# A change to a kernel

A Trainium2 kernel in Tile. Each change is traced through the code before it is run; then its result is given, and at the end why.

## The reference

~~~python
import numpy as np
import jax
import jax.numpy as jnp
def _softmax(x, axis=-1):
    return jax.nn.softmax(x, axis=axis)
def _gelu(x):
    return jax.nn.gelu(x, approximate=True)
def _silu(x):
    return jax.nn.silu(x)
def _sigmoid(x):
    return jax.nn.sigmoid(x)
def _layernorm(x, axis=-1, eps=1e-5):
    m = jnp.mean(x, axis=axis, keepdims=True)
    v = jnp.var(x, axis=axis, keepdims=True)
    return (x - m) / jnp.sqrt(v + eps)
def _scatter_add(tgt, idx, src, axis=0):
    return tgt.at[idx].add(src)
def _segment_sum(src, seg, n):
    return jax.ops.segment_sum(src, seg, n)
kernel_name = 'mk_adj_resnorm_d2_adj_256_4917a7'
def setup_inputs(seed: int = 0):
    np.random.seed(seed)
    _w = jnp.asarray
    def _rec_inputs():
        import jax
        import jax.numpy as jnp
        _gk = jax.random.key(seed)
        x = -0.0002928 + 1 * jax.random.normal(jax.random.fold_in(_gk, 1), (8, 2048, 256), jnp.float32)
        _a = jax.random.bernoulli(jax.random.fold_in(_gk, 2), 0.00390625, (2048, 2048))
        _a = jnp.logical_or(_a, jnp.swapaxes(_a, -1, -2))
        _a = jnp.logical_or(_a, jnp.eye(2048, dtype=bool))
        adj = _a.astype(jnp.int32)
        return x, adj
    x, adj = _rec_inputs()
    def _L0_gnn_setup():
        import jax, jax.numpy as jnp
        import numpy as np
        ALPHA = 0.2
        NEG_INF = -1000000000000.0
        key = jax.random.key(seed)
        k1, k2, k3, k4, k5 = jax.random.split(key, 5)
        B, N, C_in, C_out = (8, 2048, 256, 256)
        inp = jax.random.normal(k1, (B, N, C_in), dtype=jnp.float32)
        adj = jax.random.randint(k2, (N, N), 0, 2, dtype=jnp.int32)
        limit = 1.414 * np.sqrt(6.0 / (C_in + C_out))
        W1 = jax.random.uniform(k3, (C_in, C_out), jnp.float32, -limit, limit)
        W2 = jax.random.uniform(k4, (C_in, C_out), jnp.float32, -limit, limit)
        W3 = jax.random.uniform(k5, (C_in, C_out), jnp.float32, -limit, limit)
        return {'inp': inp, 'adj': adj, 'W1': W1, 'W2': W2, 'W3': W3}
    _L0_gnn_all = _L0_gnn_setup()
    _L0_gnn_in = {k: v for k, v in _L0_gnn_all.items() if k in ('W1', 'W2', 'W3', )}
    del _L0_gnn_all
    def _L1_gnn_setup():
        import jax, jax.numpy as jnp
        import numpy as np
        IN_DIM = 256
        OUT_DIM = 64
        NUM_HEADS = 4
        ALPHA = 0.2
        NEG_INF = -9000000000000000.0
        key = jax.random.key(seed)
        k1, k2, k3, k4 = jax.random.split(key, 4)
        B, N = (4, 2048)
        h = jax.random.normal(k1, (B, N, IN_DIM), dtype=jnp.float32)
        adj = jax.random.randint(k2, (N, N), 0, 2, dtype=jnp.int32)
        W = jax.random.normal(k3, (IN_DIM, NUM_HEADS * OUT_DIM), dtype=jnp.float32) * (1.0 / np.sqrt(IN_DIM))
        a = jax.random.normal(k4, (2 * OUT_DIM,), dtype=jnp.float32) * (1.0 / np.sqrt(2 * OUT_DIM))
        return {'h': h, 'adj': adj, 'W': W, 'a': a}
    _L1_gnn_all = _L1_gnn_setup()
    _L1_gnn_in = {k: v for k, v in _L1_gnn_all.items() if k in ('W', 'a', )}
    del _L1_gnn_all
    return {
        "x": x,
        "adj": adj,
        "L0_gnn_W1": _L0_gnn_in["W1"],
        "L0_gnn_W2": _L0_gnn_in["W2"],
        "L0_gnn_W3": _L0_gnn_in["W3"],
        "L1_gnn_W": _L1_gnn_in["W"],
        "L1_gnn_a": _L1_gnn_in["a"],
    }
def reference(x, adj, L0_gnn_W1, L0_gnn_W2, L0_gnn_W3, L1_gnn_W, L1_gnn_a):
    import jax
    import jax.numpy as jnp
    def _L0_gnn_ref(inp, adj, W1, W2, W3):
        import jax, jax.numpy as jnp
        import numpy as np
        ALPHA = 0.2
        NEG_INF = -1000000000000.0
        h1 = jnp.einsum('bnc,cd->bnd', inp, W1)
        h2 = jnp.einsum('bnc,cd->bnd', inp, W2)
        h3 = jnp.einsum('bnc,cd->bnd', inp, W3)
        e = jnp.einsum('bnd,bmd->bnm', h1, h2)
        e = jax.nn.leaky_relu(e, ALPHA)
        e = jnp.where(adj[None, :, :] > 0, e, NEG_INF)
        attention = jax.nn.softmax(e, axis=-1)
        h_prime = jnp.einsum('bnm,bmd->bnd', attention, h3)
        return jax.nn.relu(h_prime)
    def _L1_gnn_ref(h, adj, W, a):
        import jax, jax.numpy as jnp
        import numpy as np
        IN_DIM = 256
        OUT_DIM = 64
        NUM_HEADS = 4
        ALPHA = 0.2
        NEG_INF = -9000000000000000.0
        B, N, _ = h.shape
        H, D = (NUM_HEADS, OUT_DIM)
        q = (h @ W).reshape(B, N, H, D)
        a_src, a_dst = (a[:D], a[D:])
        e_src = jnp.einsum('bnhd,d->bnh', q, a_src)
        e_dst = jnp.einsum('bnhd,d->bnh', q, a_dst)
        e = e_src[:, :, None, :] + e_dst[:, None, :, :]
        e = jnp.where(e >= 0, e, ALPHA * e)
        mask = (adj > 0)[None, :, :, None]
        e = jnp.where(mask, e, NEG_INF)
        attn = jax.nn.softmax(e, axis=2)
        h_prime = jnp.einsum('bijh,bjhd->bihd', attn, q)
        return jax.nn.elu(h_prime.reshape(B, N, H * D))
    x = _layernorm(x + _L0_gnn_ref(x, adj, L0_gnn_W1, L0_gnn_W2, L0_gnn_W3), axis=-1)
    x = _layernorm(x + _L1_gnn_ref(x, adj, L1_gnn_W, L1_gnn_a), axis=-1)
    return x
_drawn_inputs = setup_inputs
def setup_inputs(seed=0):
    import zlib
    import numpy as np
    out = dict(_drawn_inputs(seed))
    spreads = {}
    factors = {}
    for name, (base, spread) in spreads.items():
        noise = np.random.default_rng([zlib.crc32(name.encode()), seed]).standard_normal(out[name].shape)
        drawn = base * np.exp(spread * noise) if base else spread * noise
        out[name] = jnp.asarray(drawn.astype(out[name].dtype))
    for name, factor in factors.items():
        out[name] = (out[name] * factor).astype(out[name].dtype)
    return out
~~~

## The kernel

This version passes the check below. Parts that the changes do not touch are left out, as marked.

~~~python
import math
from collections import deque
from contextlib import ExitStack
import concourse.bass as bass
import concourse.tile as tile
from concourse import mybir
from concourse.bass import ts
from concourse.masks import make_identity
from concourse._compat import with_exitstack
F32 = mybir.dt.float32
BF16 = mybir.dt.bfloat16
I32 = mybir.dt.int32
I16 = mybir.dt.int16
I8 = mybir.dt.int8
AF = mybir.ActivationFunctionType
ALU = mybir.AluOpType
AX = mybir.AxisListType
PSUM = bass.MemoryType.PSUM
AT = bass.IndirectOffsetOnAxis
P = 128
ALPHA = 0.2
EPS = 1e-5
H = 4
D = 64
MASKED = -127.0
DOWN = 2.0**-60
UP = 2.0**60
LOWEST = -3.0e38
SLOTS = (38, 24, 23, 21, 20, 19, 19, 18, 17, 17, 16, 15, 15, 14, 13, 12)
CHUNK = 2
RING = 16
LEAD = 5
LATE = 6
SHARE = 5
FAR = float(2**16)
class Weights:
    def __init__(self, nc, const, tmp, ps_tile, w1, w2, w3, wq, a, C, tag):
        KC = C // P
        self.ident = const.tile([P, P], F32, tag="ident", name=f"{tag}ident")
        make_identity(nc, self.ident)
        self.mhalf = const.tile([P, 1], F32, tag="mhalf", name=f"{tag}mhalf")
        nc.gpsimd.memset(self.mhalf, -0.5)
        self.roots = const.tile([P, 2], F32, tag="roots", name=f"{tag}roots")
        nc.gpsimd.memset(self.roots[:, 0:1], EPS)
        nc.gpsimd.memset(self.roots[:, 1:2], -math.log(2.0) / 3.0)
        self.w3 = const.tile([P, KC, C], F32, tag="w3", name=f"{tag}w3_sb")
        self.wqs = const.tile([P, KC, C + 2 * H], F32, tag="wqs", name=f"{tag}wqs")
        self.A = const.tile([P, KC, C], F32, tag="A", name=f"{tag}A")
        a_bc = const.tile([P, 2 * D], F32, tag="a_bc", name=f"{tag}a_bc")
        w12 = tmp.tile([P, 2, KC, C], F32, tag="t", name=f"{tag}w12")
        for t, src in ((w12[:, 0], w1), (w12[:, 1], w2), (self.w3, w3)):
            nc.scalar.dma_start(t, src.rearrange("(k p) d -> p k d", p=P))
        nc.scalar.dma_start(self.wqs[:, :, :C], wq.rearrange("(k p) d -> p k d", p=P))
        nc.scalar.dma_start(a_bc, a.rearrange("(o d) -> o d", o=1).to_broadcast([P, 2 * D]))
        self.given = w12, a_bc
        self.of = nc, tmp, ps_tile, C, tag
    def products(self):
        nc, tmp, ps_tile, C, tag = self.of
        w12, a_bc = self.given
        KC = C // P
        wT = tmp.tile([P, 2, KC, C], F32, tag="t", name=f"{tag}wT")
        for i in range(2):
            pt = ps_tile(f"{tag}ps_w{i}")
            ptv = pt[:, : KC * C].rearrange("p (k d) -> p k d", k=KC)
            for kd in range(KC):
                for kc in range(KC):
                    nc.tensor.transpose(
                        ptv[:, kd, ts(kc, P)], w12[:, i, kc, ts(kd, P)], self.ident
                    )
            nc.vector.tensor_copy(wT[:, i], ptv)
        pa = ps_tile(f"{tag}ps_A")
        for kc in range(KC):
            for kd in range(KC):
                nc.tensor.matmul(
                    pa[:, ts(kc, C)],
                    lhsT=wT[:, 0, kd, ts(kc, P)],
                    rhs=wT[:, 1, kd, :],
                    start=(kd == 0),
                    stop=(kd == KC - 1),
                )
        nc.vector.tensor_copy(self.A, pa[:, : KC * C].rearrange("p (k d) -> p k d", k=KC))
        for k in range(KC):
            for j in range(2):
                prod = tmp.tile([P, H, D], F32, tag="t", name=f"{tag}wa_{k}_{j}")
                nc.vector.tensor_tensor(
                    prod,
                    self.wqs[:, k, :C].rearrange("p (h d) -> p h d", h=H),
                    a_bc[:, ts(j, D)].unsqueeze(1).to_broadcast([P, H, D]),
                    ALU.mult,
                )
                nc.vector.tensor_reduce(
                    self.wqs[:, k, C + (1 - j) * H : C + (2 - j) * H], prod, AX.X, ALU.add
                )
    def rows_of(self, nc, const, j, C):
        self.wd = const.tile([P, C // P, P], F32, tag="wd", name="wd")
        nc.gpsimd.memset(self.wd, 0.0)
        for k in range(C // P):
            nc.vector.tensor_copy(
                self.wd[:, k, :].rearrange("p (h r) -> p h r", h=H)[:, :, 0],
                self.wqs[:, k, C + (1 - j) * H : C + (2 - j) * H],
            )
# ... lines 102 to 114 left out
):
    nc = tc.nc
    B, N, C = x.shape
    NT = N // P
    KC = C // P
    HB = B // 2
    HC = HB * C
    HG = HB * H
    HW = HC // 2
    CD = C + H
    QW = 2 * CD
    offs = [sum(SLOTS[:t]) for t in range(NT)]
    total = sum(SLOTS)
    const = ctx.enter_context(tc.tile_pool(name="const", bufs=1))
    ring = ctx.enter_context(tc.tile_pool(name="ring", bufs=RING))
    xop = ctx.enter_context(tc.tile_pool(name="xown", bufs=2))
    xrp = ctx.enter_context(tc.tile_pool(name="xres", bufs=3))
    gp = ctx.enter_context(tc.tile_pool(name="g", bufs=2))
    wp = ctx.enter_context(tc.tile_pool(name="wide", bufs=4))
    qp = ctx.enter_context(tc.tile_pool(name="q", bufs=1))
    hsp = ctx.enter_context(tc.tile_pool(name="hs", bufs=2))
    ep = ctx.enter_context(tc.tile_pool(name="e", bufs=3))
    sp = ctx.enter_context(tc.tile_pool(name="small", bufs=4))
    ps = ctx.enter_context(tc.tile_pool(name="ps", bufs=4, space=PSUM))
    psa = ctx.enter_context(tc.tile_pool(name="psa", bufs=4, space=PSUM))
    def ps_tile(name):
        return ps.tile([P, 512], F32, tag="ps", name=name)
    def acc_tile(name):
        return psa.tile([P, 512], F32, tag="acc", name=name)
    def ring_tile(name):
        return ring.tile([P, CHUNK * 2 * QW], F32, tag="ring", name=name)
    def wide_tile(name):
        return wp.tile([P, 2 * QW], F32, tag="t", name=name)
    def gather(dst, table, index):
        nc.gpsimd.indirect_dma_start(
            out=dst, out_offset=None, in_=table, in_offset=AT(ap=index, axis=0),
            bounds_check=table.shape[0] - 1, oob_is_err=False,
        )
    def scatter(group, table, index, src):
        nc.gpsimd.engine_nop()
        ins = nc.gpsimd.indirect_dma_start(
            out=table, out_offset=AT(ap=index, axis=0), in_=src, in_offset=None
        )
        tc.declare_no_dep(ins.ins, group=group, reason="no row is written twice")
        tc.add_to_no_dep_group(group, ins.ins)
    xg = [tc.dram_tile([N, HC], F32, name=f"xg_{h}") for h in range(2)]
    edges = tc.dram_tile([N, N], F32, name="edges")
    x1s = [tc.dram_tile([N, HC], F32, name=f"x1s_{h}") for h in range(2)]
# ... lines 163 to 171 left out
    for it in range(NT):
        r = ring_tile(f"adj_{it}")
        nc.sync.dma_start(r[:, :N].bitcast(I32), adj[ts(it, P), :])
        adjs.append(r)
    count = xrp.tile([P, N], I16, tag="xr", name="count")
    nc.gpsimd.iota(count, pattern=[[1, N]], base=1, channel_multiplier=0)
    ids = const.tile([P, NT], F32, tag="ids", name="ids")
# ... lines 179 to 181 left out
    meta = hsp.tile([P, NT, 8], F32, tag="hs", name="meta")
    nc.gpsimd.memset(meta, 0.0)
    cap = const.tile([P, NT], F32, tag="cap", name="cap")
# ... lines 185 to 187 left out
    ones = const.tile([P, P], F32, tag="ones", name="ones")
    nc.gpsimd.memset(ones, 1.0)
    deg = const.tile([P, NT], F32, tag="deg", name="deg")
    junk = hsp.tile([P, N], BF16, tag="hs", name="junk")
    def numbered(v):
        nc.vector.scalar_tensor_tensor(v, v.bitcast(I32), 0.0, count, ALU.is_gt, ALU.mult)
    for it in range(NT):
        v = adjs[it][:, :N]
        numbered(v)
        nc.scalar.activation(junk, v, AF.Sign, accum_out=deg[:, it : it + 1])
        nc.sync.dma_start(edges[ts(it, P), :], v)
        if it == 5:
            for b in range(HB):
                nc.sync.dma_start(xg[0][:, ts(b, C)], x[b])
    key = const.tile([P, NT], F32, tag="key", name="key")
    nc.vector.scalar_tensor_tensor(key, deg, float(N), ids, ALU.mult, ALU.subtract)
    nkey = const.tile([P, NT], F32, tag="nkey", name="nkey")
# ... lines 205 to 217 left out
    rank = const.tile([P, NT], F32, tag="rank", name="rank")
    ranki = const.tile([P, NT], I32, tag="ranki", name="ranki")
    sign = const.tile([P, NT // 2], F32, tag="sign", name="sign")
# ... lines 221 to 243 left out
    ranked = const.tile([P, 2, NT], F32, tag="ranked", name="ranked")
# ... lines 245 to 250 left out
    order = const.tile([P, NT], I32, tag="order", name="order")
    nc.vector.tensor_copy(order, ranked[:, 0, :])
    degs = ranked[:, 1, :]
    orderR = const.tile([P, NT, 2], I32, tag="orderR", name="orderR")
    orderP = const.tile([P, NT, 2], I32, tag="orderP", name="orderP")
    half = const.tile([P, NT, 2], F32, tag="half", name="half")
    oidx = const.tile([P, 2, 2, NT, 2], I32, tag="oidx", name="oidx")
    idx = const.tile([P, total], I32, tag="idx", name="idx")
    neg = const.tile([P, total], F32, tag="neg", name="neg")
    nc.vector.tensor_scalar(
        half.rearrange("p t r -> p (t r)"),
        ids[:, 0:1].to_broadcast([P, 2 * NT]), 63.5, None, ALU.is_gt,
    )
    for r in range(2):
# ... lines 265 to 275 left out
        nc.vector.tensor_copy(orderR[:, :, r], pr)
    nc.vector.scalar_tensor_tensor(orderP, orderR, 2.0, half, ALU.mult, ALU.add)
    setup.__exit__(None, None, None)
    ctx.enter_context(tc.manual_schedule(engines={mybir.EngineType.Pool}))
    def checks():
        worst = wide_tile("worst")[:, :P]
        nc.gpsimd.memset(worst, 0.0)
        bad = const.tile([P, 2 * NT], F32, tag="bad", name="bad")
        nc.vector.tensor_tensor(bad[:, :NT], degs, cap, ALU.is_gt)
        nc.vector.tensor_scalar(bad[:, NT:], degs, 0.5, None, ALU.is_lt)
        nc.vector.tensor_reduce(worst[:, 0:1], bad, AX.X, ALU.max)
        yield
        pb = ps_tile("ps_bad")
        nc.tensor.transpose(pb[:, :P], worst, ident)
        yield
        most = const.tile([P, 1], F32, tag="most", name="most")
        nc.vector.tensor_reduce(most[0:1, :], pb[0:1, :P], AX.X, ALU.max)
        nc.vector.tensor_copy(flag, most[0:1, :])
        yield
        nc.vector.scalar_tensor_tensor(half, half, 2.0 * N, orderR, ALU.mult, ALU.add)
        for h in range(2):
            for j in range(2):
                nc.vector.tensor_scalar(
                    oidx[:, h, j], half, float((h * HB + j) * N), None, ALU.add
                )
    up = list(range(NT))[::-1]
    def statistics(y, name):
        st = sp.tile([P, HB, nc.vector.BN_STATS_DIM], F32, tag="st", name=f"st_{name}", bufs=2)
        mv = sp.tile([P, HB, nc.vector.BN_AGGR_DIM], F32, tag="mv", name=f"mv_{name}")
        for b in range(HB):
            nc.vector.bn_stats(st[:, b, :], y[:, b, :])
            nc.vector.bn_aggr(mv[:, b, :], st[:, b, :])
            if b % 2 == 1:
                yield
        return mv
    def factors(mv, name):
        rstd = sp.tile([P, HB], F32, tag="rstd", name=f"rstd_{name}")
        z = sp.tile([P, HB], F32, tag="z", name=f"z_{name}", bufs=2)
        nc.scalar.activation(z, mv[:, :, 1], AF.Ln, bias=w.roots[:, 0:1])
        nc.scalar.activation(z, z, AF.Exp, bias=w.roots[:, 1:2], scale=-0.5)
        nc.vector.tensor_tensor(rstd, z, z, ALU.mult)
        nc.vector.scalar_tensor_tensor(rstd, mv[:, :, 1], EPS, rstd, ALU.add, ALU.mult)
        nc.vector.scalar_tensor_tensor(
            rstd, rstd, 3.0 * 2.0 ** (-2.0 / 3.0), z, ALU.subtract, ALU.mult, reverse0=True
        )
        nmr = sp.tile([P, HB], F32, tag="nmr", name=f"nmr_{name}")
        nc.vector.scalar_tensor_tensor(nmr, mv[:, :, 0], -1.0, rstd, ALU.mult, ALU.mult)
        return rstd, nmr
    def normalise(dst, y, b, rstd, nmr):
        nc.scalar.activation(
            dst[:, b, :], y[:, b, :], AF.Identity,
            bias=nmr[:, b : b + 1], scale=rstd[:, b : b + 1],
        )
    def transposed(src, name, dst):
        for i in range(2):
            pt = ps_tile(f"ps_t_{name}_{i}")
            for j in range(4):
                nc.tensor.transpose(pt[:, ts(j, P)], src[:, ts(4 * i + j, P)], ident)
            yield
            nc.scalar.copy(dst[:, ts(i, 512)], pt)
        yield
    def projected(srcT, weight, name, evict):
        for i in range(2):
            pp = ps_tile(f"ps_p_{name}_{i}")
            for j in range(2):
                for k in range(KC):
                    nc.tensor.matmul(
                        pp[:, ts(j, C)],
                        lhsT=srcT[:, ts((2 * i + j) * KC + k, P)],
                        rhs=weight[:, k, :],
                        start=(k == 0),
                        stop=(k == KC - 1),
                    )
            yield
            evict(i, pp)
        yield
    class Unit:
        def __init__(self, layer, h, t):
            self.layer, self.h, self.t = layer, h, t
            self.K = SLOTS[t]
            self.name = f"{layer}_{h}_{t}"
            n = self.K if self.K <= RING * CHUNK * 3 // 4 else -(-self.K // 2)
            self.parts = [(k, min(n, self.K - k)) for k in range(0, self.K, n)]
            self.chunks = [[] for _ in self.parts]
            self.p = [None] * len(self.parts)
            self.ps = [None] * len(self.parts)
            self.m, self.s = [], []
            self.ready = False
    scored, tabled = [0], [0]
    evictions = deque()
    late = deque()
    clock = [0]
    credits = [RING]
    jobs = deque()
    def chunk_job(u, i, c):
        k0, K = u.parts[i]
        n = min(CHUNK, K - c * CHUNK)
        r = ring_tile(f"s_{u.name}_{i}_{c}")
        table = (xg, qg)[u.layer][u.h]
        rows = r[:, : CHUNK * table.shape[1]].rearrange("p (s w) -> p s w", s=CHUNK)
        for s in range(n):
            o = offs[u.t] + k0 + c * CHUNK + s
            gather(rows[:, s, :], table[:, :], idx[:, o : o + 1])
        u.chunks[i].append((rows, n, clock[0]))
    def pump():
        while jobs and credits[0] > 0 and jobs[0][0]():
            credits[0] -= 1
            jobs.popleft()[1]()
    listed = [False] * NT
    loaded = {}
    def list_job(t):
        r = ring_tile(f"nb_{t}")[:, :N]
        if t in up[:3]:
            gather(r.bitcast(I32), adj, order[:, t : t + 1])
        else:
            gather(r, edges[:, :], order[:, t : t + 1])
        loaded[t] = r
    def neighbours(t):
        K, o = SLOTS[t], offs[t]
        while t not in loaded:
            yield
        v = loaded[t]
        if t in up[:3]:
            numbered(v)
        rounds = -(-K // 8)
        m = sp.tile([P, 40], F32, tag="m", name=f"m_{t}")
        for i in range(rounds):
            nc.vector.max(m[:, ts(i, 8)], v)
            yield
            if i + 1 < rounds:
                nc.vector.match_replace(v, m[:, ts(i, 8)], v, 0.0)
                yield
        credits[0] += 1
        nc.vector.tensor_scalar(neg[:, o : o + K], m[:, :K], 0.5, LOWEST, ALU.is_lt, ALU.mult)
        far = sp.tile([P, 40], F32, tag="far", name=f"far_{t}", bufs=2)[:, :K]
        nc.vector.tensor_scalar(far, m[:, :K], 0.5, FAR, ALU.is_lt, ALU.mult)
        nc.vector.scalar_tensor_tensor(
            idx[:, o : o + K], m[:, :K], 1.0, far, ALU.subtract, ALU.add
        )
        listed[t] = True
    def before0(u):
        xo = xop.tile([P, HC], F32, tag="xo", name=f"xo_{u.name}")
        gather(xo, xg[u.h][:, :], order[:, u.t : u.t + 1])
        u.xr = xrp.tile([P, 2, HW], F32, tag="xr", name=f"xr_{u.name}")
        for r in range(2):
            for c in range(2):
                nc.sync.dma_start(
                    u.xr[64 * c : 64 * c + 64, r, :], xo[64 * r : 64 * r + 64, ts(c, HW)]
                )
        for _ in range(4):
            yield
        xT = wide_tile(f"xT_{u.name}")
        yield from transposed(xo, f"x_{u.name}", xT)
        while scored[0] < u.index - 1:
            yield
        u.g = gp.tile([P, HC], F32, tag="g", name=f"g_{u.name}")
        yield from projected(
            xT, w.A, f"g_{u.name}", lambda i, pp: nc.scalar.copy(u.g[:, ts(i, 512)], pp)
        )
        u.ready = True
    def logits0(u):
        while not u.ready:
            yield 0
        for i, (k0, K) in enumerate(u.parts):
            n, o = f"{u.name}_{i}", offs[u.t] + k0
            e = ep.tile([P, HB, K], F32, tag="e", name=f"e_{n}")
            for k in range(K):
                c, s = divmod(k, CHUNK)
                while len(u.chunks[i]) <= c:
                    yield 0
# ... lines 446 to 448 left out
                for b in range(HB):
                    jt = sp.tile([P, C], BF16, tag="j", name=f"j_{n}_{k}_{b}", bufs=1)
# ... lines 451 to 467 left out
            m = sp.tile([P, HG], F32, tag="m1", name=f"m_{n}")[:, :HB]
# ... lines 469 to 472 left out
            sm = sp.tile([P, HG], F32, tag="s1", name=f"s_{n}")[:, :HB]
            nc.vector.tensor_reduce(sm, p, AX.X, ALU.add)
            if len(u.parts) == 1:
                nc.vector.reciprocal(sm, sm)
                nc.vector.tensor_tensor(p, p, sm.unsqueeze(2).to_broadcast(wide), ALU.mult)
            u.m.append(m)
            u.s.append(sm)
            u.p[i] = p
            yield 0
    def shares(u, G):
        f = sp.tile([P, 2, HG], F32, tag="f", name=f"f_{u.name}", bufs=1)[:, :, :G]
        top = sp.tile([P, HG], F32, tag="top", name=f"top_{u.name}", bufs=1)[:, :G]
# ... lines 485 to 493 left out
        fs = sp.tile([P, 2, 2, HG // 2], F32, tag="fs", name=f"fs_{u.name}", bufs=1)
        fs = fs[:, :, :, : G // 2]
        for r in range(2):
# ... lines 497 to 507 left out
            nc.vector.tensor_copy(fs[:, :, r, :], pf)
        return fs
    def add_slot(u, acc, k, K, rows, s):
        w_ = (C, CD)[u.layer]
        for c in range(2):
            for r in range(2):
# ... lines 514 to 524 left out
    def sums0(u):
        accs = []
        for i, (k0, K) in enumerate(u.parts):
# ... lines 528 to 530 left out
            for k in range(K):
                c, s = divmod(k, CHUNK)
                rows, n, _ = u.chunks[i][c]
                for b in range(HB):
# ... lines 535 to 541 left out
                yield 1
            accs.append(acc)
        def evict():
            u.hs = hsp.tile([P, HC], F32, tag="hs", name=f"hs_{u.name}")
            if len(accs) == 1:
                for r in range(2):
                    nc.scalar.copy(u.hs[:, ts(r, HW)], accs[0][r])
                return
            fs = shares(u, HB)
            for r in range(2):
                for j in range(2):
                    v = u.hs[:, ts(2 * r + j, C)]
                    nc.scalar.activation(
                        v, accs[0][r][:, ts(j, C)], AF.Copy, scale=fs[:, 0, r, j : j + 1]
                    )
                    nc.vector.scalar_tensor_tensor(
                        v, accs[1][r][:, ts(j, C)], fs[:, 1, r, j : j + 1], v, ALU.mult, ALU.add
                    )
        evictions.append(evict)
    def after0(u):
        h, t, n = u.h, u.t, u.name
        while evictions:
            evictions.popleft()()
        hs = u.hs
        hT = wide_tile(f"hT_{n}")
        yield from transposed(hs, f"h_{n}", hT)
        y = wide_tile(f"y0_{n}")[:, :HC]
        def residual(i, pp):
            nc.vector.scalar_tensor_tensor(
                y[:, ts(i, 512)], pp, 0.0, u.xr[:, i, :], ALU.max, ALU.add
            )
        yield from projected(hT, w.w3, f"h_{n}", residual)
        yb = y.rearrange("p (b c) -> p b c", b=HB)
        mv = yield from statistics(yb, n)
        yield
        yield
        rstd, nmr = factors(mv, n)
        yield
        for b in range(HB):
            normalise(yb, yb, b, rstd, nmr)
            if b % 2 == 1:
                yield
        nc.sync.dma_start(x1s[h][ts(t, P), :], y)
        x1T = wide_tile(f"x1T_{n}")
        yield from transposed(y, f"x1_{n}", x1T)
        qrow = qp.tile([P, 2, QW], F32, tag="q", name=f"q_{n}")
        so = sp.tile([P, 2, HG // 2], F32, tag="so", name=f"so_{n}", bufs=2)
        for i in range(HB):
            r, j = divmod(i, 2)
            pq = ps_tile(f"ps_q_{n}_{i}")
            for k in range(KC):
                nc.tensor.matmul(
                    pq[:, : C + 2 * H],
                    lhsT=x1T[:, ts(i * KC + k, P)],
                    rhs=w.wqs[:, k, :],
                    start=(k == 0),
                    stop=(k == KC - 1),
                )
            yield
            nc.scalar.copy(qrow[:, r, ts(j, CD)], pq[:, :CD])
            nc.vector.tensor_copy(so[:, r, ts(j, H)], pq[:, CD : CD + H])
        for c in range(2):
            nc.sync.dma_start(
                own_d[h][ts(t, P), ts(c, HG // 2)].rearrange("(r p) g -> p r g", r=2),
                so[64 * c : 64 * c + 64],
            )
        def store():
            for r in range(2):
                scatter(
                    f"q{h}",
                    qg[h].rearrange("n (q c) -> (n q) c", q=2),
                    orderP[:, t, r : r + 1],
                    qrow[:, r, :],
                )
            tabled[0] += 1
        late.append((clock[0] + 8, store))
    def before1(u):
        h, t = u.h, u.t
        u.own = sp.tile([P, HG], F32, tag="own", name=f"own_{u.name}")
        nc.sync.dma_start(u.own, own_d[h][ts(t, P), :])
        u.ready = True
        yield
    def logits1(u):
        while not u.ready:
            yield 0
        for i, (k0, K) in enumerate(u.parts):
            n, o = f"{u.name}_{i}", offs[u.t] + k0
            wide = [P, K, HG]
            so = u.own.rearrange("p (b g) -> p b g", b=HB)
            e = ep.tile(wide, F32, tag="e", name=f"e_{n}")
            for c in range(-(-K // CHUNK)):
                while len(u.chunks[i]) <= c:
                    yield 0
                while clock[0] < u.chunks[i][c][2] + 5:
                    yield 0
                rows, ns, _ = u.chunks[i][c]
                nc.vector.tensor_tensor(
                    e[:, c * CHUNK : c * CHUNK + ns, :].rearrange("p s (b g) -> p s b g", b=HB),
                    rows[:, :ns, :].rearrange("p s (b w) -> p s b w", b=HB)[:, :, :, C:],
                    so.unsqueeze(1).to_broadcast([P, ns, HB, H]),
                    ALU.add,
                )
                yield ns
            p = e
            nc.vector.scalar_tensor_tensor(p, e, ALPHA, e, ALU.mult, ALU.max)
            nc.vector.tensor_tensor(
                p, p, neg[:, o : o + K].unsqueeze(2).to_broadcast(wide), ALU.add
            )
            yield 0
            m = sp.tile([P, HG], F32, tag="m1", name=f"m1_{n}")
            nc.vector.tensor_reduce(m, p.rearrange("p k c -> p c k"), AX.X, ALU.max)
            nc.vector.tensor_tensor(p, p, m.unsqueeze(1).to_broadcast(wide), ALU.subtract)
            nc.scalar.activation(p, p, AF.Exp)
            yield 0
            yield 0
            pw = ps_tile(f"p_{n}")[:, : K * HG].rearrange("p (k c) -> p k c", k=K)
            sm = sp.tile([P, HG], F32, tag="s1", name=f"s1_{n}")
            nc.vector.tensor_reduce(sm, p.rearrange("p k c -> p c k"), AX.X, ALU.add)
            if len(u.parts) == 1:
                nc.vector.reciprocal(sm, sm)
                nc.vector.tensor_tensor(pw, p, sm.unsqueeze(1).to_broadcast(wide), ALU.mult)
                for k in range((SHARE - 1) * CHUNK, K, SHARE * CHUNK):
                    own = p[:, k : min(k + CHUNK, K), :]
                    some = [P, own.shape[1], HG]
                    nc.vector.tensor_tensor(own, own, sm.unsqueeze(1).to_broadcast(some), ALU.mult)
            else:
                nc.vector.tensor_copy(pw, p)
            u.m.append(m)
            u.s.append(sm)
            u.p[i], u.ps[i] = pw, p
            yield 0
    def sums1(u):
        u.xr = xrp.tile([P, 2, HW], F32, tag="xr", name=f"xr_{u.name}")
        nc.sync.dma_start(u.xr.rearrange("p r c -> p (r c)"), x1s[u.h][ts(u.t, P), :])
        while evictions:
            evictions.popleft()()
        u.accs = []
        for i, (k0, K) in enumerate(u.parts):
# ... lines 680 to 700 left out
            for c in range(chunks):
                if c % SHARE == 0 and c + SHARE - 1 < chunks:
                    weighted(c + SHARE - 1)
                if c % SHARE != SHARE - 1:
                    weighted(c)
                rows, n, _ = u.chunks[i][c]
                for s in range(n):
                    add_slot(u, acc, c * CHUNK + s, K, rows, s)
                    if s == n - 1:
                        credits[0] += 1
                    yield 1
            u.accs.append(acc)
    def after1(u):
        h, t, n = u.h, u.t, u.name
        v = u.accs[0]
        if len(u.accs) == 2:
            fs = shares(u, HG)
            v = wide_tile(f"v_{n}")[:, :HC]
            v = [v[:, ts(r, HW)] for r in range(2)]
            v2 = wide_tile(f"v2_{n}")[:, :HC]
            for r in range(2):
                for i, d in ((0, v[r]), (1, v2[:, ts(r, HW)])):
                    nc.vector.tensor_tensor(
                        d.rearrange("p (a d) -> p a d", d=D),
                        u.accs[i][r].rearrange("p (a d) -> p a d", d=D),
                        fs[:, i, r, :].unsqueeze(2).to_broadcast([P, HG // 2, D]),
                        ALU.mult,
                    )
                nc.vector.tensor_tensor(v[r], v[r], v2[:, ts(r, HW)], ALU.add)
            yield
        ex = wide_tile(f"ex_{n}")[:, :HC]
        for r in range(2):
            nc.scalar.activation(ex[:, ts(r, HW)], v[r], AF.Exp)
        nc.scalar.activation(ex, ex, AF.Relu, bias=ones[:, 0:1], scale=-1.0)
        yield
        yield
        y = u.xr.rearrange("p r c -> p (r c)")
        nc.vector.tensor_tensor(y, y, ex, ALU.subtract)
        yield
        for r in range(2):
            nc.vector.scalar_tensor_tensor(
                u.xr[:, r, :], v[r], 0.0, u.xr[:, r, :], ALU.max, ALU.add
            )
        yield
        yb = y.rearrange("p (b c) -> p b c", b=HB)
        mv = yield from statistics(yb, n)
        def store(o):
            for r in range(2):
                for j in range(2):
                    scatter(
                        "out",
                        out.rearrange("b n c -> (b n) c"),
                        oidx[:, h, j, t, r : r + 1],
                        o[:, 2 * r + j, :],
                    )
        rstd, nmr = factors(mv, n)
        o = wide_tile(f"o_{n}")[:, :HC].rearrange("p (b c) -> p b c", b=HB)
        yield
        for b in range(HB):
            normalise(o, yb, b, rstd, nmr)
            if b % 2 == 1:
                yield
        late.append((clock[0] + LATE, lambda: store(o)))
    units = [Unit(0, h, t) for h in range(2) for t in up]
    mixed = up[:8] + up[15:] + up[8:15]
    units += [Unit(1, 0, t) for t in mixed] + [Unit(1, 1, t) for t in mixed[::-1]]
    for j, u in enumerate(units):
        if j == 0:
            for t in up[:3]:
                jobs.append((lambda: True, lambda t=t: list_job(t)))
        elif j + 2 < NT:
            t = up[j + 2]
            jobs.append((lambda: True, lambda t=t: list_job(t)))
        for i, (k0, K) in enumerate(u.parts):
            for c in range(-(-K // CHUNK)):
                jobs.append(
                    (
                        lambda u=u: listed[u.t] and (u.layer == 0 or tabled[0] >= NT * (u.h + 1)),
                        lambda u=u, i=i, c=c: chunk_job(u, i, c),
                    )
                )
    for j, u in enumerate(units):
        u.index = j
    before = (before0, before1)
    logits = (logits0, logits1)
    sums = (sums0, sums1)
    after = (after0, after1)
    ahead = [0.0]
    def all_logits():
        for u in units:
            yield from logits[u.layer](u)
            scored[0] += 1
    def finish(u):
        yield from after[u.layer](u)
    stream = all_logits()
    queues = [deque() for _ in range(3)]
    starts, ends, lists = queues
    def tick(limit):
        pump()
        while late and late[0][0] <= clock[0]:
            late.popleft()[1]()
        for _ in range(2):
            if ahead[0] < limit:
                ahead[0] += next(stream, 0)
        for queue in queues:
            for _ in range(min(len(queue), 2)):
                if queue and next(queue[0], queue) is queue:
                    queue.popleft()
        clock[0] += 1
    for t in up[:3]:
        lists.append(neighbours(t))
    for u in units[:3]:
        starts.append(before[u.layer](u))
    ends.append(checks())
    for j, u in enumerate(units):
        begun = False
        if 0 < j and j + 2 < NT:
            lists.append(neighbours(up[j + 2]))
        while len(ends) > 1:
            tick(0)
        if 2 <= j < 10:
            b, half = divmod(j - 2, 2)
            n = ts(half, N // 2)
            nc.sync.dma_start(xg[1][n, ts(b, C)], x[HB + b, n])
        left = float(u.K)
        for share in sums[u.layer](u):
            ahead[0] -= share
            left -= share
            tick(left + units[min(j + 1, len(units) - 1)].K + LEAD)
            if not begun and left <= u.K / 2 and j + 3 < len(units):
                begun = True
                v = units[j + 3]
                starts.append(before[v.layer](v))
        ends.append(finish(u))
    while any(queues) or late:
        tick(0)
@with_exitstack
def general_path(
    ctx: ExitStack,
    tc: tile.TileContext,
    x: bass.AP,
    adj: bass.AP,
    w1: bass.AP,
    w2: bass.AP,
    w3: bass.AP,
    wq: bass.AP,
    a: bass.AP,
    out: bass.AP,
):
    nc = tc.nc
    B, N, C = x.shape
    NT = N // P
    KC = C // P
    NCH = N // 512
    const = ctx.enter_context(tc.tile_pool(name="gconst", bufs=1))
    maskp = ctx.enter_context(tc.tile_pool(name="gmask", bufs=1))
    xp = ctx.enter_context(tc.tile_pool(name="gxrow", bufs=NT))
    widep = ctx.enter_context(tc.tile_pool(name="gwide", bufs=2 * H))
    valp = ctx.enter_context(tc.tile_pool(name="gval", bufs=1))
    tp = ctx.enter_context(tc.tile_pool(name="gt", bufs=4))
    ptp = ctx.enter_context(tc.tile_pool(name="gpT", bufs=2))
    ep = ctx.enter_context(tc.tile_pool(name="gepi", bufs=2))
    sp = ctx.enter_context(tc.tile_pool(name="gsmall", bufs=8))
    ps = ctx.enter_context(tc.tile_pool(name="gps", bufs=3, space=PSUM))
    psa = ctx.enter_context(tc.tile_pool(name="gpsa", bufs=2, space=PSUM))
    def ps_tile(name):
        return ps.tile([P, 1024], F32, tag="ps", name=name)
    def wide_tile(name):
        return widep.tile([P, N], F32, tag="wide", name=name)
    w = Weights(nc, const, tp, ps_tile, w1, w2, w3, wq, a, C, "g")
    w.products()
    w.rows_of(nc, const, 1, C)
    ident = w.ident
    mask = maskp.tile([P, NT, N], I8, tag="mask", name="gmask")
    for it in range(NT):
        t = tp.tile([P, N], I32, tag="t", name=f"gadj_{it}")
        nc.scalar.dma_start(t, adj[ts(it, P), :])
        nc.vector.tensor_scalar(mask[:, it, :], t, 0.0, MASKED, ALU.is_le, ALU.mult)
    def batch(b):
        xrows = []
        for it in range(NT):
            t = xp.tile([P, C], F32, tag="x", name=f"gx_{it}")
            nc.sync.dma_start(t, x[b, ts(it, P), :])
            xrows.append(t)
        def transpose_rows(dst, name):
            for g in range(NT // 4):
                pt = ps_tile(f"gps_x_{name}_{g}").rearrange("p (k n) -> p k n", k=KC)
                for j in range(4):
                    for k in range(KC):
                        nc.tensor.transpose(
                            pt[:, k, ts(j, P)], xrows[4 * g + j][:, ts(k, P)], ident
                        )
                nc.vector.tensor_copy(dst[0][:, ts(g, 512)], pt[:, 0, :])
                nc.scalar.copy(dst[1][:, ts(g, 512)], pt[:, 1, :])
        def transpose_p(t, name):
            pT = ptp.tile([P, NT, P], F32, tag="pT", name=f"gpT_{name}")
            for half in range(2):
                pt = ps_tile(f"gps_t_{name}_{half}").rearrange("p (j n) -> p j n", n=P)
                for j in range(8):
                    nc.tensor.transpose(pt[:, j, :], t[:, ts(half * 8 + j, P)], ident)
                nc.scalar.copy(pT[:, ts(half, 8), :], pt)
            return pT
        def masked_max(t, it, name):
            mx = sp.tile([P, 1], F32, tag="mx", name=f"gmx_{name}")
# ... lines 905 to 914 left out
            nm = sp.tile([P, 1], F32, tag="nm", name=f"gnm_{name}")
            nc.vector.tensor_scalar_mul(nm, mx, -1.0)
            return nm
        def layernorm(y, dst, name):
            st = sp.tile([P, nc.vector.BN_STATS_DIM], F32, tag="st", name=f"gst_{name}")
            nc.vector.bn_stats(st, y)
            mv = sp.tile([P, nc.vector.BN_AGGR_DIM], F32, tag="mv", name=f"gmv_{name}")
            nc.vector.bn_aggr(mv, st)
            rstd = sp.tile([P, 1], F32, tag="rstd", name=f"grstd_{name}")
            nc.gpsimd.tensor_scalar_add(rstd, mv[:, 1:2], EPS)
            nc.gpsimd.tensor_tensor(rstd, rstd, w.mhalf, ALU.pow)
            nc.vector.tensor_scalar(dst, y, mv[:, 0:1], rstd, ALU.subtract, ALU.mult)
# ... lines 927 to 942 left out
        h3 = valp.tile([P, NT, C], F32, tag="val", name="gh3")
# ... lines 944 to 955 left out
        for it in range(NT):
            t = tp.tile([P, N], F32, tag="t", name=f"gt0_{it}")
            for half in range(2):
                pe = ps_tile(f"gps_e_{it}_{half}")
                for j in range(2):
                    for k in range(KC):
                        nc.tensor.matmul(
                            pe[:, ts(j, 512)],
                            lhsT=gT[k][:, ts(it, P)],
                            rhs=xT[k][:, ts(2 * half + j, 512)],
                            start=(k == 0),
                            stop=(k == KC - 1),
                        )
                nc.scalar.mul(t[:, ts(half, 1024)], pe, DOWN)
            nc.vector.scalar_tensor_tensor(t, t, ALPHA, t, ALU.mult, ALU.max)
            nm = masked_max(t, it, f"0_{it}")
            sm = sp.tile([P, 1], F32, tag="sm0", name=f"gsm0_{it}")
            nc.scalar.activation(t, t, AF.Exp, bias=nm, accum_out=sm)
            pT = transpose_p(t, f"0_{it}")
            acc = psa.tile([P, 512], F32, tag="acc", name=f"gacc0_{it}")[:, :C]
# ... lines 976 to 979 left out
            rs = sp.tile([P, 1], F32, tag="rs0", name=f"grs0_{it}")
            nc.vector.reciprocal(rs, sm)
            u = ep.tile([P, C], F32, tag="u", name=f"gu0_{it}")
            nc.scalar.activation(u, acc, AF.Relu, scale=rs)
            y = ep.tile([P, C], F32, tag="y", name=f"gy0_{it}")
# ... lines 985 to 988 left out
        dT = tp.tile([P, N], F32, tag="t", name="gdT")
# ... lines 990 to 1001 left out
        q = valp.tile([P, NT, C], F32, tag="val", name="gq")
        s = sp.tile([P, NT, H], F32, tag="s", name="gs", bufs=1)
# ... lines 1004 to 1019 left out
        for h in range(H):
            d1.append(wide_tile(f"gd1_{h}"))
            nc.gpsimd.partition_broadcast(d1[h], dT[32 * h : 32 * h + 1, :])
            d2.append(wide_tile(f"gd2_{h}"))
            nc.vector.tensor_scalar_mul(d2[h], d1[h], ALPHA)
        for it in range(NT):
            sm = sp.tile([P, H], F32, tag="sm1", name=f"gsm1_{it}")
            acc = psa.tile([P, 512], F32, tag="acc", name=f"gacc1_{it}")[:, :C]
            for h in range(H):
                t = tp.tile([P, N], F32, tag="t", name=f"gt1_{it}_{h}")
# ... lines 1030 to 1043 left out
            rs = sp.tile([P, H], F32, tag="rs1", name=f"grs1_{it}")
            nc.vector.reciprocal(rs, sm)
            u = ep.tile([P, C], F32, tag="u", name=f"gu1_{it}")
# ... lines 1047 to 1052 left out
            n = ep.tile([P, C], F32, tag="n", name=f"gn_{it}")
            nc.vector.tensor_scalar_min(n, u, 0.0)
            nc.scalar.activation(n, n, AF.Exp)
            y = ep.tile([P, C], F32, tag="y", name=f"gy1_{it}")
            nc.vector.scalar_tensor_tensor(y, n, -1.0, xrows[it], ALU.add, ALU.add)
            nc.vector.scalar_tensor_tensor(y, u, 0.0, y, ALU.max, ALU.add)
            layernorm(y, xrows[it], f"1_{it}")
            nc.sync.dma_start(out[b, ts(it, P), :], xrows[it])
    with tc.For_i(0, B, 1) as b:
        batch(b)
# ... lines 1063 to 1074 left out
):
    nc = tc.nc
    flagp = ctx.enter_context(tc.tile_pool(name="flag", bufs=1))
    flag = flagp.tile([1, 1], I32, tag="flag", name="flag")
# ... lines 1079 to 1084 left out
_INS = ["x", "adj", "L0_gnn_W1", "L0_gnn_W2", "L0_gnn_W3", "L1_gnn_W", "L1_gnn_a"]
def kernel(**inputs):
# ... lines 1087 to 1093 left out
    for name in _INS:
        v = _np.ascontiguousarray(inputs[name])
        arrays[f"in_{name}_dram"] = v
        args.append(
            nc.dram_tensor(
# ... lines 1099 to 1102 left out
    args.append(nc.dram_tensor("out_0_dram", shape, F32, kind="ExternalOutput").ap())
    with _tile.TileContext(nc) as tc:
        kernel_body(tc, *args)
    r = _run(nc, [arrays], core_ids=[0])
    return r.results[0]["out_0_dram"]
~~~

## The check

Each version is built for the chip and then run in the instruction-level simulator with its race detector on. The run must end, and the outputs must be finite and agree with the reference within bounds. A version can fail by a data race, a semaphore race, a deadlock, NaN or inf, wrong values, a read of memory that it has not written, or a refusal by the build. The simulator fills memory that was never written with NaN and refuses most reads of bytes that still belong to an earlier tile. Tile gives a tile its slot at its first write; tiles of one tag take their slots in the order in which the code first writes them, while other ready work may be reordered; a deadlock over slots is found when the kernel is built.

## Change 1, to the kernel above

~~~diff
--- before.py
+++ after.py
@@ -31,6 +31,7 @@
 RING = 16
 LEAD = 5
 LATE = 6
+LEADERS = 6
 SHARE = 5
 FAR = float(2**16)
 class Weights:
@@ -361,7 +362,7 @@
             self.ps = [None] * len(self.parts)
             self.m, self.s = [], []
             self.ready = False
-    scored, tabled = [0], [0]
+    scored, tabled = [0], [0, 0]
     evictions = deque()
     late = deque()
     clock = [0]
@@ -613,7 +614,7 @@
                     orderP[:, t, r : r + 1],
                     qrow[:, r, :],
                 )
-            tabled[0] += 1
+            tabled[h] += 1
         late.append((clock[0] + 8, store))
     def before1(u):
         h, t = u.h, u.t
@@ -761,21 +762,26 @@
             if b % 2 == 1:
                 yield
         late.append((clock[0] + LATE, lambda: store(o)))
-    units = [Unit(0, h, t) for h in range(2) for t in up]
+    units = [Unit(0, 0, t) for t in up[:LEADERS]]
+    for t, v in zip(up, up[LEADERS:]):
+        units += [Unit(0, 1, t), Unit(0, 0, v)]
+    units += [Unit(0, 1, t) for t in up[NT - LEADERS :]]
     mixed = up[:8] + up[15:] + up[8:15]
     units += [Unit(1, 0, t) for t in mixed] + [Unit(1, 1, t) for t in mixed[::-1]]
+    def listing(j):
+        return 0 < j < 2 * NT - 2 and units[j + 2].h == 0
     for j, u in enumerate(units):
         if j == 0:
             for t in up[:3]:
                 jobs.append((lambda: True, lambda t=t: list_job(t)))
-        elif j + 2 < NT:
-            t = up[j + 2]
+        elif listing(j):
+            t = units[j + 2].t
             jobs.append((lambda: True, lambda t=t: list_job(t)))
         for i, (k0, K) in enumerate(u.parts):
             for c in range(-(-K // CHUNK)):
                 jobs.append(
                     (
-                        lambda u=u: listed[u.t] and (u.layer == 0 or tabled[0] >= NT * (u.h + 1)),
+                        lambda u=u: listed[u.t] and (u.layer == 0 or tabled[u.h] >= NT),
                         lambda u=u, i=i, c=c: chunk_job(u, i, c),
                     )
                 )
@@ -814,14 +820,14 @@
     ends.append(checks())
     for j, u in enumerate(units):
         begun = False
-        if 0 < j and j + 2 < NT:
-            lists.append(neighbours(up[j + 2]))
+        if listing(j):
+            lists.append(neighbours(units[j + 2].t))
         while len(ends) > 1:
             tick(0)
-        if 2 <= j < 10:
-            b, half = divmod(j - 2, 2)
-            n = ts(half, N // 2)
-            nc.sync.dma_start(xg[1][n, ts(b, C)], x[HB + b, n])
+        if 1 <= j <= HB:
+            for half in range(2):
+                n = ts(half, N // 2)
+                nc.sync.dma_start(xg[1][n, ts(j - 1, C)], x[HB + j - 1, n])
         left = float(u.K)
         for share in sums[u.layer](u):
             ahead[0] -= share
~~~

### Trace

1. The diff, hunk by hunk.
 - `LEADERS = 6`: a new constant.
 - `tabled = [0, 0]`: one count per half.
 - `tabled[h] += 1`: the store of `after0` counts its own half.
 - `units`: layer 0 goes from "all of half 0, then all of half 1" to an interleaving. This moves users of `xg[h]`, `qg[h]`, `own_d[h]`, `x1s[h]` and the tags "xo", "xr", "g", "ring".
 - `listing(j)` replaces `j + 2 < NT` in the job loop and in the main loop.
 - The job condition becomes `tabled[u.h] >= NT`.
 - The loads of `xg[1]` move from `2 <= j < 10` (half a batch per trip) to `1 <= j <= HB` (one whole batch per trip). The Python name `half` is now rebound from j = 1.

2. Unit order. `up` is 15, 14, ..., 0. Units 0 to 5 are (0,0,15) to (0,0,10). `zip(up, up[6:])` gives ten pairs: units 6 and 7 are (0,1,15) and (0,0,9), units 8 and 9 are (0,1,14) and (0,0,8), and units 24 and 25 are (0,1,6) and (0,0,0). Units 26 to 31 are (0,1,5) to (0,1,0). The total is 6 + 20 + 6 = 32, each tile once per half. This closes.

3. Does each list get made once, and in time? `listing(j)` is true for `units[j + 2].h == 0` with 0 < j < 30, hence j + 2 = 3, 4, 5, 7, 9, ..., 25. That names `up[3]` to `up[15]`, 13 lists, plus three at the start, making 16. The half-1 unit of a tile always comes later than its half-0 unit (unit 6 uses tile 15, listed at the start). The last middle case, j = 23, lists tile 0 for unit 25. The job and the `neighbours` generator use the same predicate, so no list job lacks its consumer. This closes.

4. `tabled`. Each half has 16 `after0` stores, so `tabled[0]` and `tabled[1]` both reach 16. Layer 1 of half 0 waits for `tabled[0] >= 16`; the last half-0 unit is number 25, which runs before unit 32. Half 1 completes with unit 31 and its late store, long before unit 48. Jobs are popped in order, and no layer-0 job stands behind a layer-1 job. No cycle appears here.

5. `half` as a name. `checks` uses the tile `half` through the closure, in its last step. The name is rebound at j = 1 rather than j = 2. Does `checks` end within j = 0? It has three yields, so four steps; it is alone in `ends`, so it gets one step per tick. Unit 0 has K = SLOTS[15] = 12, and `yield 1` per slot gives at least 12 ticks in j = 0. It finishes by tick 4. This closes.

6. Chunk gathers from `xg[1]`. The table is complete only when the j = 4 trip has issued `xg[1][n, ts(3, C)]`. Could a chunk of unit 6 be gathered before that? K of units 0 to 5 is 12, 13, 14, 15, 15, 16, so units 4 and 5 have 8 chunks each. In the job queue, the list of `up[6]` (from j = 5) stands before unit 5's chunks, and its credit returns only through a generator appended at j = 5. Ahead of unit 6's first chunk therefore lie 8 + 1 + 8 = 17 unreleased tiles, against `RING = 16`, until unit 4's sums begin. Those sums start after the j = 4 loads. The chunk path closes, by one credit.

7. The other reader of `xg[1]` is `before0`: `gather(xo, xg[u.h][:, :], order[:, u.t : u.t + 1])`. It is its first action, before any yield, and does not pass through `pump` or the credits. When is `before0` of unit 6 started? The main loop does `v = units[j + 3]` when `left <= u.K / 2`, so unit 6 is appended to `starts` during j = 3. There K = 15: `left` reaches 7 at the eighth share, and seven shares, hence seven ticks, remain in j = 3.

8. Which columns exist then? j = 1 issued batch slot 0 (`ts(0, C)`), j = 2 slot 1, j = 3 slot 2. Slot 3, columns 768 to 1023, is issued at j = 4, after j = 3's sums and after the `while len(ends) > 1` ticks of j = 4. If the generator takes its first step in j = 3, its gather of full rows of 1024 floats is written into the program before the only writes to columns 768 to 1023.

9. Could a backlog in `starts` postpone that step past j = 4? Steps go to `queue[0]`, up to two per tick when two or more are queued. The generator before it is unit 5's, appended at j = 2 when `left` was 7, with seven ticks remaining there. It needs about seven steps up to `while scored[0] < u.index - 1`, which asks for `scored[0] >= 4`, then about four for `projected` and the end.
 Unit 3's logits must have produced its `p` for j = 3's sums to use it, and the next resumption of `stream` adds the fourth score. The limit in j = 3, `left + 15 + 5`, leaves room for that resumption. Seven ticks in j = 2 and eight in j = 3 cover the roughly twelve steps.
 Unit 4's generator needs only `scored[0] >= 3`, true around the beginning of j = 2. After the append, any remnant of unit 5's gets two steps per tick, and on its end the same loop passes to unit 6's. With seven ticks, plus any `ends` ticks opening j = 4, the first step of unit 6 falls before the j = 4 loads. The opening lines of `sums0` are left out; extra waits there would only add ticks.

10. Can Tile reorder the late load in front of this gather? Dependencies follow the order in which the code writes the accesses: the gather comes first, the load of slot 3 after it, so the load is made to wait for the read. It is ordered, hence not a race, but ordered the wrong way round. In the old order unit 16 was the first half-1 unit, started at j = 13, with the last load at j = 9.

11. What the gather returns. `xg` is a DRAM tile from `tc.dram_tile`; `xg[1]` columns 768 to 1023 have no other writer in the printed lines before j = 4 (lines 163 to 171 and other small ranges are left out). The memory is NaN-filled. `xo` thus has NaN in its last 256 columns. These pass through the DMA to `u.xr`, through `transposed`, then through the matmul with `w.A` to `u.g`. They reach batch 7's logits, and `u.xr` also enters `y` directly in `residual`. The tile itself has been written in part, and the bytes belong to no earlier tile known here, so NaN values flowing on are the likelier form than a refusal of the read.

12. Remaining places. The doubled DMAs per trip write disjoint rows of `xg[1]`, with legal shapes [1024, 256] on both sides. `before1` and `sums1` read `own_d[h]` and `x1s[h]` after the corresponding layer-0 units. No tag gains a tile or bytes.

13. Weighing. The lists, counts, chunk credits and the name `half` close. The fault is the `xo` gather of unit 6 in j = 3, one trip before the last quarter of `xg[1]` is loaded. Step 9 makes it practically sure. The forecast is NaN from the unwritten columns; the neighbouring possibility is a direct refusal as an unwritten read.

Verdict before the run: it produces NaN or inf (chance of passing: 6 in 100).

### Result

The version produced NaN or inf.

~~~text
NonfiniteError: xg_1_98 has 32768 nan elements, 25% of the runs that the gather moves
~~~

## Trying a fix

Steps 7 to 11 found this fault. `xg_1_98` is `xg[1]`, and the gather is the `xo` gather of unit 6, started in j = 3. The 32768 elements are 128 rows of 256 columns, 25% of 1024: slot 3, whose load is written only at j = 4.

~~~diff
--- before.py
+++ after.py
@@ -825,8 +825,8 @@
         while len(ends) > 1:
             tick(0)
-        if 1 <= j <= HB:
-            for half in range(2):
-                n = ts(half, N // 2)
-                nc.sync.dma_start(xg[1][n, ts(j - 1, C)], x[HB + j - 1, n])
+        if j < HB:
+            for part in range(2):
+                n = ts(part, N // 2)
+                nc.sync.dma_start(xg[1][n, ts(j, C)], x[HB + j, n])
         left = float(u.K)
         for share in sums[u.layer](u):
~~~

Trips j = 0 to 3 now load slots 0 to 3, each ahead of its sums, so slot 3 is written before `before0` of unit 6 is appended midway through j = 3. Starting at j = 0 would rebind `half` before `checks` uses that tile; the name `part` avoids it. Tiles, bytes and the DMA count stay. The remaining risk is a second fault in the interleaved order, hidden by the first, which the traced counts make small. Chance of passing: 87 in 100.

The patched version passed the check.

The pass confirms that moving the four loads to trips 0 to 3 cures the fault. The patched version was not run on a chip. The interleaving, `listing(j)` and the counts per half stay, and no extra wait is written; only the change's choice of trips 1 to 4 is given up. The new name `part` was not tested against `half`, so its need rests on the closure in `checks`. The printed code shows no other place to mend.

## Why change 1 failed

The rule that decides the case comes from the code: a table must be filled in program order before it is gathered, since a load written later can only wait for the read. Before the change, the first unit of half 1 was unit 16, started in j = 13, after the last load in j = 9.

A chip would be harmed too (not run): the same program reads whatever HBM held there, and batch 7 of tile 15's rows is computed from it.

The trace in hindsight. The forecast was right, and steps 7 and 8 decided it. Step 6 is off in "closes, by one credit": 17 tiles stand ahead, so the first chunk is the eighteenth against 16 credits and needs two returned; its claim on when unit 4's credits return rests on left-out lines of `sums0`. Step 9 leans on left-out lines of `logits0` and `sums0`; the reported share, exactly one missing slot, shows that the gather stands after the load of slot 2 and before that of slot 3. A chunk gather moves runs of the same size, so that the gather is the `xo` gather rests on steps 6 and 7. Step 11 is right on the class but not on the form: the NaN was reported at the gather's source, so the run did not show it flowing on through `xo`. The patched version keeps the lists and counts that steps 3 and 4 closed, and its pass bears them out.

To carry over. When work units are reordered over tables filled piecemeal inside the same loop, find the first reader of each table, including prefetching generators started trips ahead, and check that every piece it reads is issued, in program order, before the step in which it reads.
